# Rework of the setup block of a GNN kernel: edge-feature sums through the Gram matmul, earlier window bases, and the per-edge constant computed in a later block

A Trainium2 kernel in raw Bass, reviewed for correctness before it was run.

## The reference

~~~python
import numpy as np
import jax
import jax.numpy as jnp
def _softmax(x, axis=-1):
    return jax.nn.softmax(x, axis=axis)
def _gelu(x):
    return jax.nn.gelu(x, approximate=True)
def _silu(x):
    return jax.nn.silu(x)
def _sigmoid(x):
    return jax.nn.sigmoid(x)
def _layernorm(x, axis=-1, eps=1e-05):
    m = jnp.mean(x, axis=axis, keepdims=True)
    v = jnp.var(x, axis=axis, keepdims=True)
    return (x - m) / jnp.sqrt(v + eps)
def _scatter_add(tgt, idx, src, axis=0):
    return tgt.at[idx].add(src)
def _segment_sum(src, seg, n):
    return jax.ops.segment_sum(src, seg, n)
kernel_name = 'mk_gnn_resnorm_d1_gnn_r8_727a1e'
def setup_inputs(seed: int=0):
    np.random.seed(seed)
    _w = jnp.asarray
    def _rec_inputs():
        import jax
        import jax.numpy as jnp
        _gk = jax.random.key(seed)
        x = -0.000202 + 1 * jax.random.normal(jax.random.fold_in(_gk, 1), (12500, 128), jnp.float32)
        _s = jax.random.randint(jax.random.fold_in(_gk, 2), (100000,), 0, 12500, jnp.int32)
        _d = jax.random.randint(jax.random.fold_in(_gk, 3), (100000,), 0, 12500, jnp.int32)
        _loop = jnp.arange(12500, dtype=jnp.int32)
        src = jnp.concatenate([_s, _d, _loop])
        dst = jnp.concatenate([_d, _s, _loop])
        _o = jnp.argsort(dst, stable=True)
        src = src[_o]
        dst = dst[_o]
        edge_attr_16 = 0.00028786 + 0.999816 * jax.random.normal(jax.random.fold_in(_gk, 11), (212500, 16), jnp.float32)
        return (x, src, dst, edge_attr_16)
    x, src, dst, edge_attr_16 = _rec_inputs()
    def _L0_gnn_setup():
        import jax, jax.numpy as jnp
        import numpy as np
        BN_EPS = 1e-05
        def _bn(x, gamma, beta):
            m = jnp.mean(x, axis=0)
            v = jnp.var(x, axis=0)
            return (x - m) * jax.lax.rsqrt(v + BN_EPS) * gamma + beta
        key = jax.random.key(seed)
        ks = jax.random.split(key, 12)
        N, E, D, ED = (6250, 75000, 128, 16)
        s = lambda k, sh: jax.random.normal(k, sh, dtype=jnp.float32) * 0.05
        return {'h': jax.random.normal(ks[0], (N, D), dtype=jnp.float32), 'edge_index': jax.random.randint(ks[1], (2, E), 0, N, dtype=jnp.int64), 'edge_attr': jax.random.normal(ks[2], (E, ED), dtype=jnp.float32), 'ee_w1': s(ks[3], (ED, D)), 'ee_b1': jnp.zeros((D,), jnp.float32), 'ee_g1': jnp.ones((D,), jnp.float32), 'ee_bb1': jnp.zeros((D,), jnp.float32), 'ee_w2': s(ks[4], (D, D)), 'ee_b2': jnp.zeros((D,), jnp.float32), 'mlp_w1': s(ks[5], (D, D)), 'mlp_b1': jnp.zeros((D,), jnp.float32), 'mlp_g1': jnp.ones((D,), jnp.float32), 'mlp_bb1': jnp.zeros((D,), jnp.float32), 'mlp_w2': s(ks[6], (D, D)), 'mlp_b2': jnp.zeros((D,), jnp.float32), 'mlp_g2': jnp.ones((D,), jnp.float32), 'mlp_bb2': jnp.zeros((D,), jnp.float32)}
    _L0_gnn_all = _L0_gnn_setup()
    _L0_gnn_in = {k: v for k, v in _L0_gnn_all.items() if k in ('ee_w1', 'ee_b1', 'ee_g1', 'ee_bb1', 'ee_w2', 'ee_b2', 'mlp_w1', 'mlp_b1', 'mlp_g1', 'mlp_bb1', 'mlp_w2', 'mlp_b2', 'mlp_g2', 'mlp_bb2')}
    del _L0_gnn_all
    return {'x': x, 'src': src, 'dst': dst, 'edge_attr_16': edge_attr_16, 'L0_gnn_ee_w1': _L0_gnn_in['ee_w1'], 'L0_gnn_ee_b1': _L0_gnn_in['ee_b1'], 'L0_gnn_ee_g1': _L0_gnn_in['ee_g1'], 'L0_gnn_ee_bb1': _L0_gnn_in['ee_bb1'], 'L0_gnn_ee_w2': _L0_gnn_in['ee_w2'], 'L0_gnn_ee_b2': _L0_gnn_in['ee_b2'], 'L0_gnn_mlp_w1': _L0_gnn_in['mlp_w1'], 'L0_gnn_mlp_b1': _L0_gnn_in['mlp_b1'], 'L0_gnn_mlp_g1': _L0_gnn_in['mlp_g1'], 'L0_gnn_mlp_bb1': _L0_gnn_in['mlp_bb1'], 'L0_gnn_mlp_w2': _L0_gnn_in['mlp_w2'], 'L0_gnn_mlp_b2': _L0_gnn_in['mlp_b2'], 'L0_gnn_mlp_g2': _L0_gnn_in['mlp_g2'], 'L0_gnn_mlp_bb2': _L0_gnn_in['mlp_bb2']}
def reference(x, src, dst, edge_attr_16, L0_gnn_ee_w1, L0_gnn_ee_b1, L0_gnn_ee_g1, L0_gnn_ee_bb1, L0_gnn_ee_w2, L0_gnn_ee_b2, L0_gnn_mlp_w1, L0_gnn_mlp_b1, L0_gnn_mlp_g1, L0_gnn_mlp_bb1, L0_gnn_mlp_w2, L0_gnn_mlp_b2, L0_gnn_mlp_g2, L0_gnn_mlp_bb2):
    import jax
    import jax.numpy as jnp
    def _L0_gnn_ref(h, edge_index, edge_attr, ee_w1, ee_b1, ee_g1, ee_bb1, ee_w2, ee_b2, mlp_w1, mlp_b1, mlp_g1, mlp_bb1, mlp_w2, mlp_b2, mlp_g2, mlp_bb2):
        import jax, jax.numpy as jnp
        import numpy as np
        BN_EPS = 1e-05
        def _bn(x, gamma, beta):
            m = jnp.mean(x, axis=0)
            v = jnp.var(x, axis=0)
            return (x - m) * jax.lax.rsqrt(v + BN_EPS) * gamma + beta
        N = h.shape[0]
        src, dst = (edge_index[0], edge_index[1])
        e = jax.nn.relu(_bn(edge_attr @ ee_w1 + ee_b1, ee_g1, ee_bb1)) @ ee_w2 + ee_b2
        agg_edge = jax.ops.segment_sum(e, dst, num_segments=N)
        h = h + agg_edge
        neigh = jax.ops.segment_sum(h[src], dst, num_segments=N)
        z = h + neigh
        z = jax.nn.relu(_bn(z @ mlp_w1 + mlp_b1, mlp_g1, mlp_bb1))
        z = jax.nn.relu(_bn(z @ mlp_w2 + mlp_b2, mlp_g2, mlp_bb2))
        return z
    edge_index = jnp.stack([src, dst])
    x = _layernorm(x + _L0_gnn_ref(x, edge_index, edge_attr_16, L0_gnn_ee_w1, L0_gnn_ee_b1, L0_gnn_ee_g1, L0_gnn_ee_bb1, L0_gnn_ee_w2, L0_gnn_ee_b2, L0_gnn_mlp_w1, L0_gnn_mlp_b1, L0_gnn_mlp_g1, L0_gnn_mlp_bb1, L0_gnn_mlp_w2, L0_gnn_mlp_b2, L0_gnn_mlp_g2, L0_gnn_mlp_bb2), axis=-1)
    return x
_drawn_inputs = setup_inputs
def setup_inputs(seed=0):
    import zlib
    import numpy as np
    out = dict(_drawn_inputs(seed))
    spreads = {'L0_gnn_ee_b1': (0.0, 0.1),
     'L0_gnn_ee_g1': (1.0, 0.2),
     'L0_gnn_ee_bb1': (0.0, 0.1),
     'L0_gnn_ee_b2': (0.0, 0.1),
     'L0_gnn_mlp_b1': (0.0, 0.1),
     'L0_gnn_mlp_g1': (1.0, 0.2),
     'L0_gnn_mlp_bb1': (0.0, 0.1),
     'L0_gnn_mlp_b2': (0.0, 0.1),
     'L0_gnn_mlp_g2': (1.0, 0.2),
     'L0_gnn_mlp_bb2': (0.0, 0.1)}
    factors = {}
    for name, (base, spread) in spreads.items():
        noise = np.random.default_rng([zlib.crc32(name.encode()), seed]).standard_normal(out[name].shape)
        drawn = base * np.exp(spread * noise) if base else spread * noise
        out[name] = jnp.asarray(drawn.astype(out[name].dtype))
    for name, factor in factors.items():
        out[name] = (out[name] * factor).astype(out[name].dtype)
    return out
~~~

## The kernel before

This version passed the check below.

Parts that the change does not touch are left out, as marked.

~~~python
from contextlib import ExitStack
import numpy as np
import concourse.bass as bass
from concourse import mybir
F32, F32R, I32, BF16 = mybir.dt.float32, mybir.dt.float32r, mybir.dt.int32, mybir.dt.bfloat16
ALU = mybir.AluOpType
ACT = mybir.ActivationFunctionType
AX_X = mybir.AxisListType.X
P = 128
N, E, D, ED = 12500, 212500, 128, 16
EPS = 1e-5
GROUP_TILES = 8
GROUP_EDGES = GROUP_TILES * P
GROUPS = -(-E // GROUP_EDGES)
TILES = GROUPS * GROUP_TILES
WINDOW = 96
NEAR = 64
NARROW = 12
SPLITS = 3
BLOCKS = 100
LIST = 20
LISTS = BLOCKS // LIST
LIST_COLS = LIST * NARROW
GATHER = 6
STREAMS = 4
DENSE = 10
PAIRS = DENSE // 2
PACKS = LIST // PAIRS
MIXED_TILES = STREAMS * GATHER + DENSE
HALF_TILES = MIXED_TILES // 2
HALF_GATHER, HALF_DENSE = STREAMS // 2, DENSE // 2
ROUNDS_ALL = -(-N // NARROW)
NT = -(-(N + WINDOW) // 32) * 32
NO_NODE = 1 << 20
PAIR = 2
PARTS = 4
BODY = 4
BODIES = GROUPS // BODY
GROUP_COLS = GROUP_EDGES // PAIR
GRAM_COLS, GRAM_SLOTS = 1024, 4
GRAM_LOADS = TILES * ED // GRAM_COLS
GRAM_BODIES = GRAM_LOADS // GRAM_SLOTS
GRAM_REST = GRAM_LOADS % GRAM_SLOTS
CHUNK = 512
CHUNKS = N // CHUNK
TAIL = N - CHUNKS * CHUNK
PER = 4
BASE_ROWS = GROUPS // 2
MIXED = 48
MIXED_BODIES = MIXED // 2
REST = -(-E // P) - MIXED * MIXED_TILES
REST_GROUPS = -(-REST // GATHER)
REST_LAST = REST - (REST_GROUPS - 1) * GATHER
NEAR_GROUPS = STREAMS * MIXED
HALVES = 2 * MIXED + (REST_GROUPS + HALF_GATHER - 1) // HALF_GATHER
HALF_EDGES = HALF_TILES * P
ALL_TILES = TILES
DENSE_AT = GROUPS + HALVES * HALF_GATHER
BASES = DENSE_AT + HALVES * HALF_DENSE
BASES_KEPT = DENSE_AT + MIXED * DENSE
RING = 3
GAP = 7712
STRIDE = NT + GAP
SPLIT_AT = NT + GAP - 6912
# ... lines 65 to 71 left out
def build(nc, a):
    with ExitStack() as ctx:
        def sb(name, shape, dt=F32):
            return ctx.enter_context(nc.sbuf_tensor(name, shape, dt))
        def sem(name):
            return ctx.enter_context(nc.semaphore(name))
        table = sb("table", [P, 2, STRIDE])
        flat = table[:].rearrange("p k n -> p (k n)")
        taken = [NT, STRIDE + NT]
        def carve(k, cols, parts=P):
            taken[k] += cols
            assert taken[k] <= (k + 1) * STRIDE
            return flat[0:parts, taken[k] - cols:taken[k]]
        ea = carve(0, 4 * GROUP_COLS).rearrange("p (s n) -> p s n", s=2)
        ea_high = carve(0, 2 * GROUP_COLS).rearrange("p (s n) -> p s n", s=2).bitcast(F32R)
        ee_w1bd = carve(0, PAIR * D)
        ee_w1f = carve(0, PAIR * D)
        ee_w1high = carve(0, PAIR * D).bitcast(F32R)
        part = carve(0, GRAM_LOADS * ED).rearrange("p (n c) -> p n c", c=ED)
        part1 = carve(0, ED)
        gram1 = carve(0, ED)
        gram = carve(0, P)
        rowvec = carve(0, 3 * D).rearrange("p (k d) -> p k d", k=3)
        bnrow = carve(0, 5 * D).rearrange("p (k d) -> p k d", k=5)
        block_mask = carve(0, P)
        dst_i = carve(0, ALL_TILES).bitcast(I32)
# ... lines 98 to 101 left out
        assert NT + DENSE * MIXED <= SPLIT_AT
        h_split = flat[:, SPLIT_AT:SPLIT_AT + BLOCKS * SPLITS * D // 2].bitcast(BF16)
        rows = carve(1, 4 * GROUP_TILES * D).rearrange("p (s n) -> p s n", s=4)
        onehot = carve(1, 2 * GROUP_TILES * WINDOW).rearrange("p (s t w) -> p s t w", s=2, w=WINDOW)
        stage_x = carve(1, 4 * CHUNK).rearrange("p (s n) -> p s n", s=4)
        spare = stage_x.rearrange("p s n -> p (s n)")
        taken[1] = STRIDE + NT
        near_rows = carve(1, STREAMS * GATHER * D).rearrange("p (s n) -> p s n", s=STREAMS)
        low_match = carve(1, 2 * DENSE * P // 2).bitcast(BF16).rearrange("p (v t n) -> p v t n", v=2, t=DENSE)
        near_onehot = carve(1, 2 * GATHER * NEAR).rearrange("p (s t w) -> p s t w", s=2, w=NEAR)
        match = carve(1, DENSE * LIST_COLS // 2).bitcast(BF16).rearrange("p (k t n) -> p k t n", k=PAIRS, t=2)
        counts_odd = carve(1, LIST * P // 2).bitcast(BF16).rearrange("p (b w) -> p b w", w=P)
        ea_parts = sb("ea_parts", [P, 2, GROUP_COLS], F32R)
# ... lines 115 to 165 left out
        ps = ctx.enter_context(nc.psum_tensor("ps", [P, 8, 512], F32))
        base_dram = nc.dram_tensor("base_scratch", (BASES,), F32, kind="Internal").ap()
        h_dram = nc.dram_tensor("h_scratch", (N, D), F32, kind="Internal").ap()
        weights_in, dst_in, groups_in, base_out, base_in = (
            sem(n) for n in ("weights_in", "dst_in", "groups_in", "base_out", "base_in"))
        gram_in = [sem(f"gram_in{s}") for s in range(GRAM_SLOTS)]
        gram_summed, gram_done = sem("gram_summed"), sem("gram_done")
        base_ready, step, pe_step, cleared = sem("base_ready"), sem("step"), sem("pe_step"), sem("cleared")
        root_ready, spread = sem("root_ready"), sem("spread")
        WEIGHTS = 14 + 7
        with nc.Block() as block:
            @block.sync
            def _(sp):
                def load(s, n):
                    sp.dma_start(rows[:, s, 0:GRAM_COLS],
                                 a["edges"][:, bass.ds(n * GRAM_COLS, GRAM_COLS)]).then_inc(gram_in[s], 16)
                def reload(s, i):
                    sp.wait_ge(gram_done, i * GRAM_SLOTS + (s + 1 - GRAM_SLOTS))
                    sp.wait_ge(gram_summed, i * GRAM_SLOTS + (s + 1 - GRAM_SLOTS))
                    load(s, i * GRAM_SLOTS + s)
                for s in range(GRAM_SLOTS):
                    load(s, s)
                sp.dma_start(table[0:BASE_ROWS, 1, 0:2 * GROUP_EDGES].bitcast(I32),
                             a["dst_groups"].rearrange("(r two) e -> r (two e)", two=2)).then_inc(groups_in, 16)
                sp.dma_start(table[0:HALVES, 1, 2 * GROUP_EDGES:2 * GROUP_EDGES + HALF_EDGES].bitcast(I32),
# ... lines 191 to 198 left out
            def _(act):
# ... lines 200 to 208 left out
                for k, n in enumerate(("ee_b2", "mlp_b1", "mlp_g1", "mlp_bb1", "mlp_b2", "mlp_g2", "mlp_bb2")):
                    act.dma_start(colvec[:, k:k + 1], a[n].rearrange("(d o) -> d o", o=1)).then_inc(weights_in, 16)
                act.wait_ge(cleared, 1)
                act.activation(act_warm[:], eps[:], ACT.Sqrt)
                act.wait_ge(base_ready, 1)
                act.dma_start(base_dram[0:GROUPS].rearrange("(r two) -> r two", two=2), least[:]).then_inc(base_out, 16)
                act.dma_start(base_dram[GROUPS:DENSE_AT].rearrange("(r j) -> r j", j=HALF_GATHER),
                              least_mixed[:, 0:HALF_GATHER]).then_inc(base_out, 16)
# ... lines 217 to 219 left out
                act.dma_start(base[:], base_dram[0:BASES_KEPT].rearrange("(o g) -> o g", o=1).broadcast_to([P, BASES_KEPT])
                              ).then_inc(base_in, 16)
                act.wait_ge(pe_step, 4)
                act.activation(bnrow[:, 2, :], ps[:, 7, 0:D], ACT.Sqrt, bias=eps[:]).then_inc(root_ready, 1)
            @block.gpsimd
            def _(pool):
                pool.memset(eps[:], EPS).then_inc(cleared, 1)
                pool.memset(ones, 1.0).then_inc(cleared, 1)
                pool.memset(wide[:], 0.0).then_inc(cleared, 1)
                pool.memset(ones_bf[:], 1.0).then_inc(cleared, 1)
                pool.memset(table[:, 0, 0:NT], 0.0).then_inc(cleared, 1)
                pool.wait_ge(base_ready, 2)
                pool.memset(table[:, 1, 0:NT], 0.0).then_inc(cleared, 1)
            @block.tensor
            def _(pe):
                def gram_slot(n, s, i):
                    pe.wait_ge(gram_in[s], 16 * (i + 1))
                    for b in range(GRAM_COLS // P):
                        x = rows[:, s, b * P:(b + 1) * P]
                        mm = pe.matmul(ps[:, 0, 0:P], x, x, start=(n == 0 and b == 0), stop=True,
                                       skip_group_check=True)
                    mm.then_inc(gram_done, 1)
                for s in range(GRAM_SLOTS):
                    gram_slot(s, s, 0)
                with pe.Fori(1, GRAM_BODIES) as i:
                    for s in range(GRAM_SLOTS):
                        gram_slot(None, s, i)
                for s in range(GRAM_REST):
                    gram_slot(None, s, GRAM_BODIES)
                pe.wait_ge(cleared, 2)
                pe.wait_ge(step, 2)
                pe.wait_ge(weights_in, 16 * WEIGHTS)
                pe.matmul(ps[0:1, 1, 0:ED], ones[:, 0:1], part1, start=True, stop=True)
                pe.matmul(ps[0:ED, 2, 0:1], part1, ones[:, 0:1], start=True, stop=True)
                pe.wait_ge(spread, 3)
                pe.matmul(ps[:, 2, 8:9], ones, wide[:, 0:1], start=True, stop=False)
                pe.matmul(ps[:, 2, 8:9], ones, wide[:, 3:4], start=False, stop=True)
                pe.matmul(ps[:, 3, 0:ED], gram, fold[:], start=True, stop=True).then_inc(pe_step, 1)
                pe.wait_ge(step, 5)
                pe.matmul(ps[0:ED, 4, 0:ED], fold[:], gram1, start=True, stop=True)
                pe.matmul(ps[0:ED, 5, 0:ED], mean_row[:], mean_row[:], start=True, stop=True).then_inc(pe_step, 1)
                pe.wait_ge(step, 7)
                pe.matmul(ps[0:ED, 6, 0:D], cov[:], ee_w1, start=True, stop=True).then_inc(pe_step, 1)
                pe.wait_ge(step, 9)
                pe.matmul(ps[:, 7, 0:D], ones[0:ED, :], prod[:, 0, :], start=True, stop=True)
                pe.matmul(ps[:, 7, D:2 * D], ones[0:ED, :], prod[:, 1, :], start=True, stop=True
                          ).then_inc(pe_step, 1)
                pe.wait_ge(step, 15)
                pe.matmul(ps[:, 0, 0:1], ee_shift[0:1, :], ones[0:1, 0:1], start=True, stop=True).then_inc(pe_step, 1)
                pe.wait_ge(step, 18)
                pe.matmul(ps[:, 1, 0:1], ee_w2[:], shift_col[:], start=True, stop=True).then_inc(pe_step, 1)
            @block.vector
            def _(dve):
                steps = [0]
                def link(ins):
                    steps[0] += 1
                    ins.then_inc(step, 1)
                    dve.wait_ge(step, steps[0])
                def sum_slot(s, i):
                    dve.wait_ge(gram_in[s], 16 * (i + 1))
                    dve.tensor_reduce(part[:, bass.ds(i * GRAM_SLOTS + s, 1), :],
                                      rows[:, s, 0:GRAM_COLS].rearrange("p (n c) -> p c n", c=ED),
                                      AX_X, ALU.add).then_inc(gram_summed, 1)
                for s in range(GRAM_SLOTS):
                    sum_slot(s, 0)
                dve.wait_ge(groups_in, 32)
                groups = table[0:BASE_ROWS, 1, 0:2 * GROUP_EDGES].bitcast(I32).rearrange("r (two e) -> r two e", two=2)
                mixed = table[0:HALVES, 1, 2 * GROUP_EDGES:2 * GROUP_EDGES + HALF_EDGES].bitcast(I32)
                parts_of = ((0, HALF_GATHER, mixed[:, 0:HALF_GATHER * GATHER * P]),
                            (HALF_GATHER, HALF_GATHER + HALF_DENSE, mixed[:, HALF_GATHER * GATHER * P:]))
                for op, near, far in ((ALU.min, least, least_mixed), (ALU.max, most, most_mixed)):
                    dve.tensor_reduce(near[:], groups, AX_X, op)
                    for first, last, edges in parts_of:
                        ins = dve.tensor_reduce(far[:, first:last], edges.rearrange("r (j e) -> r j e", j=last - first),
                                                AX_X, op)
                    ins.then_inc(base_ready, 1)
                dve.wait_ge(dst_in, 16)
                dve.wait_ge(base_ready, 2)
                dve.tensor_tensor(most[:], most[:], least[:], ALU.subtract)
                dve.tensor_tensor(most_mixed[:], most_mixed[:], least_mixed[:], ALU.subtract)
                dve.tensor_copy(rel[:], dst_i).then_inc(spread, 1)
                dve.wait_ge(spread, 1)
                dve.tensor_scalar(most[:], most[:], float(WINDOW), None, ALU.is_ge)
                dve.tensor_scalar(most_mixed[:, 0:HALF_GATHER], most_mixed[:, 0:HALF_GATHER], float(NEAR), None, ALU.is_ge)
                dve.tensor_scalar(most_mixed[:, HALF_GATHER:], most_mixed[:, HALF_GATHER:], float(NARROW), None, ALU.is_ge
                                  ).then_inc(spread, 1)
                dve.wait_ge(cleared, 3)
                dve.wait_ge(spread, 2)
                dve.tensor_reduce(wide[0:BASE_ROWS, 0:1], most[:], AX_X, ALU.max)
                dve.tensor_reduce(wide[0:HALVES, 3:4], most_mixed[:], AX_X, ALU.max).then_inc(spread, 1)
                with dve.Fori(1, GRAM_BODIES) as i:
                    for s in range(GRAM_SLOTS):
                        sum_slot(s, i)
                for s in range(GRAM_REST):
                    sum_slot(s, GRAM_BODIES)
                dve.wait_ge(gram_summed, GRAM_LOADS)
                link(dve.tensor_reduce(part1, part.rearrange("p n c -> p c n"), AX_X, ALU.add))
                dve.wait_ge(gram_done, GRAM_LOADS)
                dve.wait_ge(weights_in, 16 * WEIGHTS)
                link(dve.tensor_tensor(gram, ps[:, 0, 0:P], block_mask, ALU.mult))
                dve.wait_ge(pe_step, 1)
                link(dve.tensor_scalar(mean_row[:], ps[0:1, 1, 0:ED], 1.0 / E, None, ALU.mult))
                link(dve.tensor_scalar(mean_col[:], ps[0:ED, 2, 0:1], 1.0 / E, None, ALU.mult))
                link(dve.tensor_copy(gram1, ps[:, 3, 0:ED]))
                dve.wait_ge(pe_step, 2)
                link(dve.tensor_scalar(cov1[:], ps[0:ED, 4, 0:ED], 1.0 / E, None, ALU.mult))
                link(dve.tensor_tensor(cov[:], cov1[:], ps[0:ED, 5, 0:ED], ALU.subtract))
                dve.wait_ge(pe_step, 3)
                link(dve.tensor_tensor(prod[:, 0, :], ps[0:ED, 6, 0:D], ee_w1, ALU.mult))
                link(dve.tensor_scalar(prod[:, 1, :], ee_w1, mean_col[:, 0:1], None, ALU.mult))
                dve.wait_ge(pe_step, 4)
                dve.wait_ge(root_ready, 1)
                link(dve.reciprocal(bnrow[:, 0, :], bnrow[:, 2, :]))
                link(dve.tensor_tensor(bnrow[:, 1, :], bnrow[:, 0, :], rowvec[:, 1, :], ALU.mult))
                link(dve.tensor_tensor(bnrow[:, 2, :], ps[:, 7, D:2 * D], rowvec[:, 0, :], ALU.add))
                link(dve.tensor_tensor(bnrow[:, 3, :], rowvec[:, 0, :], bnrow[:, 2, :], ALU.subtract))
                link(dve.tensor_tensor(bnrow[:, 4, :], bnrow[:, 3, :], bnrow[:, 1, :], ALU.mult))
                link(dve.tensor_tensor(ee_shift, bnrow[:, 4, :], rowvec[:, 2, :], ALU.add))
                dve.tensor_scalar(ee_negshift[:], ee_shift, -1.0, None, ALU.mult)
                link(dve.tensor_tensor(ee_w1f.rearrange("r (q d) -> r q d", q=PAIR),
                                       ee_w1bd.rearrange("r (q d) -> r q d", q=PAIR),
                                       bnrow[:, 1:2, :].broadcast_to([P, PAIR, D]), ALU.mult))
                link(dve.tensor_scalar(ee_w1high, ee_w1f, low_rows[:, 1:2], None, ALU.mult))
                dve.tensor_tensor(ee_w1parts[:], ee_w1f, ee_w1high.bitcast(F32), ALU.subtract)
                dve.wait_ge(pe_step, 5)
                link(dve.tensor_copy(shift_col[:], ps[:, 0, 0:1]))
                dve.wait_ge(pe_step, 6)
                link(dve.tensor_tensor(per_edge[:], ps[:, 1, 0:1], colvec[:, 0:1], ALU.add))
                link(dve.tensor_scalar(wide[:, 1:2], ps[:, 2, 8:9], 0.5, None, ALU.is_ge))
                link(dve.tensor_scalar(wide[:, 2:3], wide[:, 1:2], -1.0, 1.0, ALU.mult, ALU.add))
                link(dve.tensor_scalar(rounds_i[:], wide[0:1, 1:2], float(ROUNDS_ALL - 1), 1.0, ALU.mult, ALU.add))
                dve.wait_ge(base_in, 16)
                dve.tensor_scalar(base[:, GROUPS:DENSE_AT], base[:, GROUPS:DENSE_AT], wide[:, 2:3], float(NEAR),
                                  ALU.mult, ALU.subtract)
                dve.tensor_scalar(base[:, DENSE_AT:], base[:, DENSE_AT:], wide[:, 2:3], float(NARROW),
                                  ALU.mult, ALU.subtract)
                link(dve.tensor_scalar(base[:, 0:GROUPS], base[:, 0:GROUPS], wide[:, 2:3], float(WINDOW),
                                       ALU.mult, ALU.subtract))
                in_groups = rel[:, 0:TILES].rearrange("p (g t) -> p g t", t=GROUP_TILES)
                dve.tensor_copy(ps[:, 5, 0:WINDOW], iota)
                dve.tensor_tensor(in_groups, in_groups,
                                  base[:, 0:GROUPS].unsqueeze(2).broadcast_to([P, GROUPS, GROUP_TILES]), ALU.subtract)
        ea_in = [sem("ea_in0"), sem("ea_in1")]
        high_done, parts_done, features_done, clamped, onehot_done, sums_done, added, halved = (
            sem(n) for n in ("high_done", "parts_done", "features_done", "clamped", "onehot_done", "sums_done", "added",
                             "halved"))
        idx_in = [sem("idx_in0"), sem("idx_in1")]
        src_in = sem("src_in")
# ... lines 368 to 376 left out
        def open_round(windows):
            with nc.Block() as block:
# ... lines 379 to 383 left out
                def _(dve):
                    at = 0
                    for first, last, views, width in windows:
# ... lines 387 to 390 left out
                        at += last - first
        def move_base(dve, first, last, width):
            dve.tensor_scalar(base[:, first:last], base[:, first:last], float(width), None, ALU.add)
        def window_sums(dve):
            nodes = ps[:, 5, 0:WINDOW]
            def make_onehot(g, u):
                wait(dve, sums_done, g - 1)
                dve.tensor_tensor(onehot[:, u % 2],
                                  nodes.unsqueeze(1).broadcast_to([P, GROUP_TILES, WINDOW]),
                                  rel[:, bass.ds(g * GROUP_TILES, GROUP_TILES)].unsqueeze(2)
                                  .broadcast_to([P, GROUP_TILES, WINDOW]), ALU.is_equal).then_inc(onehot_done, 1)
            def clamp(g, u):
                dve.wait_ge(features_done, g + 1)
# ... lines 404 to 409 left out
            def add_window(g, u):
# ... lines 411 to 415 left out
                dve.tensor_tensor(here, here, made, ALU.add
                                  ).then_inc(added, 1)
            def body(i, last=False):
                for u in range(BODY):
                    if not (last and u == BODY - 1):
# ... lines 421 to 431 left out
        with nc.Fori(0, rounds):
            open_round([(0, GROUPS, [rel[:, 0:TILES]], WINDOW)])
            with nc.Block() as block:
# ... lines 435 to 461 left out
                def _(pool):
                    def split(i, u):
                        wait(pool, features_done, i * BODY + (u - 1))
                        pool.wait_ge(high_done, i * BODY + u + 1)
                        pool.tensor_tensor(ea_parts[:, u % 2, :],
                                           ea[:, u // 2, (u % 2) * GROUP_COLS:(u % 2 + 1) * GROUP_COLS],
                                           ea_high[:, u % 2, :].bitcast(F32), ALU.subtract).then_inc(parts_done, 1)
                    def halve(i, u):
                        pool.wait_ge(onehot_done, i * BODY + u + 1)
                        wait(pool, sums_done, i * BODY + (u - 1))
                        pool.tensor_tensor(halves[:, u % 2], onehot[:, u % 2, 0:GROUP_TILES // 2],
                                           onehot[:, u % 2, GROUP_TILES // 2:], ALU.add).then_inc(halved, 1)
                    def body(i, last=False):
                        for u in range(BODY):
                            if not (last and u == BODY - 1):
# ... lines 477 to 484 left out
                def _(pe):
                    def features(g, u):
                        wait(pe, clamped, g - 1)
                        pe.wait_ge(parts_done, g + 1)
                        for pair in range(GROUP_TILES // PAIR):
                            mm = pe.matmul(ps[:, 2 * (u % 2) + pair // 2, (pair % 2) * PAIR * D:(pair % 2 + 1) * PAIR * D],
                                           ea_parts[:, u % 2, pair * P:(pair + 1) * P], ee_w1parts[:],
                                           start=True, stop=True)
                        mm.then_inc(features_done, 1)
                    def sums(g, u):
                        wait(pe, added, g - 1)
# ... lines 496 to 501 left out
                        for t in range(GROUP_TILES):
                            mm = pe.matmul(ps[:, 4 + 2 * (u % 2), 0:WINDOW], rows[:, u % 2, t * D:(t + 1) * D],
                                           onehot[:, u % 2, t, :], start=(t == 0), stop=(t == GROUP_TILES - 1))
                        mm.then_inc(sums_done, 1)
                    def body(i, last=False):
                        for u in range(BODY):
                            g = i * BODY + u
# ... lines 509 to 567 left out
        with nc.Block() as block:
            @block.sync
            def _(sp):
                def load(c, s, n):
                    wait(sp, h_ready, c - 3)
                    sp.dma_start(stage_x[:, s % 4, 0:n], a["x_t"][:, bass.ds(c * CHUNK, n)]).then_inc(x_in[s % 4], 16)
                def store(c, s, n):
                    sp.wait_ge(h_copied, c + 1)
                    sp.dma_start(rows_of(h_dram, c, n), staged_rows[0:n // PER, s % 4, :]).then_inc(h_out[s % 4], 16)
                sp.dma_start(wide_iota, a["iota"]).then_inc(wide_iota_in, 16)
                lagging(sp, [load] + 4 * [between] + [store], slots=8)
                for s in range(4):
                    sp.wait_ge(h_out[s], 16 * (CHUNKS // 4 + (s == 0)))
            @block.tensor
            def _(pe):
                def project(c, s, n):
                    wait(pe, h_half, c - 3)
                    pe.matmul(ps[:, s % 4, 0:n], ee_w2[:], table[:, 0, bass.ds(c * CHUNK, n)], start=True, stop=True
                              ).then_inc(projected, 1)
                def turn_h(c, s, n):
                    pe.wait_ge(h_ready, c + 1)
                    wait(pe, high_kept, c - 3)
                    wait(pe, rest_ready, c - 3)
                    turn(pe, 4 + s % 4, staged_h[:, s % 4, :], CHUNK).then_inc(turned, 1)
                lagging(pe, [project, between, turn_h], slots=8)
            @block.vector
            def _(dve):
                def combine(c, s, n):
                    dve.wait_ge(projected, c + 1)
                    wait(dve, turned, c - 3)
                    wait(dve, h_kept, c - 3)
# ... lines 599 to 607 left out
                                      ).then_inc(h_ready, 1)
                def rest(c, s, n):
                    dve.wait_ge(high_kept, c + 1)
                    wait(dve, low_kept, c - 3)
                    dve.tensor_tensor(in_blocks(rests[s % 4]), in_blocks(ps[:, 4 + s % 4, :]), splits_of(c, 0),
                                      ALU.subtract).then_inc(rest_ready, 1)
                in_groups = rel[:, 0:TILES].rearrange("p (g t) -> p g t", t=GROUP_TILES)
                dve.tensor_tensor(in_groups, in_groups,
                                  base[:, 0:GROUPS].unsqueeze(2).broadcast_to([P, GROUPS, GROUP_TILES]), ALU.add
                                  ).then_inc(bits, 1)
                dve.wait_ge(bits, 1)
                near_base = base[:, GROUPS:GROUPS + NEAR_GROUPS].rearrange("p (h j) -> p h j", j=HALF_GATHER)
                dense_base = base[:, DENSE_AT:].rearrange("p (h t) -> p h t", t=HALF_DENSE)
                for j in range(HALF_GATHER):
                    dve.tensor_tensor(gathered_rel[:, :, j, :], gathered_rel[:, :, j, :], near_base[:, :, j:j + 1]
                                      .broadcast_to([P, 2 * MIXED, GATHER]), ALU.subtract)
                dve.tensor_tensor(dense_rel, dense_rel, dense_base, ALU.subtract)
                for r in range(REST_GROUPS):
# ... lines 626 to 643 left out
            def _(act):
                def keep(c, s, n):
                    act.wait_ge(h_ready, c + 1)
                    act.copy(table[:, 0, bass.ds(c * CHUNK, n)], staged_h[:, s % 4, 0:n]).then_inc(h_kept, 1)
                def copy_rows(c, s, n):
                    act.wait_ge(turned, c + 1)
# ... lines 650 to 653 left out
        LIST_BANKS, PACK_BANKS = (1, 2, 3), (5, 7)
        LISTED = LISTS * PAIRS
# ... lines 656 to 659 left out
        with nc.Fori(0, rounds):
            open_round([(GROUPS, DENSE_AT, [gathered_rel[:, :, j, :] for j in range(HALF_GATHER)] + [rest_rel], NEAR),
                        (DENSE_AT, BASES_KEPT, [dense_rel], NARROW)])
            with nc.Block() as block:
# ... lines 664 to 704 left out
                def _(pe):
                    def list_pair(s, v, c, k):
# ... lines 707 to 709 left out
                        for t in range(2):
                            mm = pe.matmul(ps[:, LIST_BANKS[p % RING], t * LIST_COLS:(t + 1) * LIST_COLS],
                                           low_match[:, v, 2 * k + t, :], match[:, k, t, :], start=True, stop=True)
                        mm.then_inc(listed, 1)
                    def pack(s, v, c, k):
                        if k == 0:
# ... lines 716 to 724 left out
                        if k == PAIRS - 1:
                            mm.then_inc(packed, 1)
                    def sums(g, u, s, tiles=GATHER):
                        wait(pe, added, g - 1)
                        pe.wait_ge(onehot_done, g + 1)
                        pe.wait_ge(gathered[u], s * (16 * GATHER) + 16 * tiles)
                        for t in range(tiles):
                            mm = pe.matmul(ps[:, 4 + 2 * (u % 2), 0:NEAR], near_rows[:, u, t * D:(t + 1) * D],
                                           near_onehot[:, u % 2, t, :], start=(t == 0), stop=(t == tiles - 1))
                        mm.then_inc(sums_done, 1)
                    def fold(s, v):
                        pe.wait_ge(splits_summed, s + 1)
                        pe.matmul(ps[:, PACK_BANKS[v], SPLITS * D:(SPLITS + 1) * D], quarters, ident[:],
                                  start=True, stop=True).then_inc(folded, 1)
                    def body(i, first=False):
                        for v in range(2):
                            s = i * 2 + v
# ... lines 742 to 782 left out
                def _(dve):
# ... lines 784 to 807 left out
                    def add_window(g, u, denses):
# ... lines 809 to 812 left out
                        here = table[:, 0, bass.ds(at, NEAR)]
                        dve.tensor_tensor(here, here, ps[:, 4 + 2 * (u % 2), 0:NEAR], ALU.add).then_inc(added, 1)
                    def add_dense(s, v, t, windows):
                        at = dve.value_load(base_i[0:1, bass.ds(s * DENSE + (DENSE_AT - GROUPS + t), 1)], min_val=0, max_val=N)
# ... lines 817 to 823 left out
                    def sum_splits(s, v):
                        dve.wait_ge(packed, (s + 1) * LISTS)
                        wait(dve, folded, s)
                        dve.tensor_reduce(quarters, ps[:, PACK_BANKS[v], 0:SPLITS * D].rearrange("p (k d) -> p d k", k=SPLITS),
                                          AX_X, ALU.add).then_inc(splits_summed, 1)
                    def unit(s, v, first=False, last=False):
                        for c in range(LISTS):
                            if c == 0 and not last:
# ... lines 832 to 840 left out
                            for k in range(PAIRS):
# ... lines 842 to 847 left out
                                if c in (2, 3) and not first:
                                    add_dense(s - 1, 1 - v, (c - 2) * PAIRS + k, s * STREAMS + c)
                    def body(i, first=False, last=False):
                        for v in range(2):
                            unit(i * 2 + v, v, first and v == 0, last and v == 1)
# ... lines 853 to 856 left out
                    dve.tensor_scalar(bits_of[0], src_dense, 2, P - 1, ALU.arith_shift_right, ALU.bitwise_and)
                    dve.tensor_scalar(bits_of[1], src_dense, 9, None, ALU.arith_shift_right).then_inc(prepared, 1)
                    dve.wait_ge(prepared, 1)
                    dve.tensor_copy(src_low, bits_of[0]).then_inc(prepared, 1)
                    dve.tensor_scalar(key, bits_of[1], float(PER * NARROW), None, ALU.mult)
                    dve.wait_ge(prepared, 2)
                    dve.tensor_scalar(bits_of[0], src_dense, PER - 1, None, ALU.bitwise_and).then_inc(prepared, 1)
                    dve.wait_ge(prepared, 3)
                    dve.scalar_tensor_tensor(key, bits_of[0], float(NARROW), key, ALU.mult, ALU.add
# ... lines 866 to 869 left out
                    dve.wait_ge(prepared, 4)
                    dve.tensor_scalar(t1, dense_rel, float(NARROW), None, ALU.is_lt).then_inc(prepared, 1)
                    dve.wait_ge(prepared, 5)
                    dve.scalar_tensor_tensor(t2, dense_rel, 0.0, t1, ALU.is_ge, ALU.mult)
                    dve.scalar_tensor_tensor(key_of, dense_rel, 1.0, key_of, ALU.add, ALU.add).then_inc(prepared, 1)
                    dve.wait_ge(prepared, 6)
                    dve.tensor_tensor(key_of, key_of, t2, ALU.mult).then_inc(prepared, 1)
                    dve.wait_ge(prepared, 7)
                    dve.tensor_scalar(key_of, key_of, 1.0, None, ALU.subtract).then_inc(prepared, 1)
                    dve.wait_ge(prepared, 8)
                    for some in counts:
                        ins = dve.memset(some[:, :, DENSE * NARROW:], 0.0)
                    ins.then_inc(padded_counts, 1)
                    make_keys(0, 0)
                    for k in range(PAIRS):
# ... lines 885 to 905 left out
        BANKS = 8
        staged_out, staged_relu = rows[:, :, 0:CHUNK], rows[:, :, CHUNK:2 * CHUNK]
        for layer in range(2):
            weight, bias = (mlp_w1, 1) if layer == 0 else (mlp_w2, 4)
            source, out = (z, y1) if layer == 0 else (y1, y2)
            with nc.Block() as block:
                @block.tensor
                def _(pe, layer=layer, weight=weight, source=source):
                    def dense(c, s, n):
# ... lines 915 to 917 left out
                        moving = staged_relu[:, s % 4, 0:n] if layer else source[:, bass.ds(c * CHUNK, n)]
                        pe.matmul(ps[:, s, 0:n], weight[:], moving, start=True, stop=True).then_inc(made[layer], 1)
                    over_chunks(pe, dense, slots=BANKS)
                @block.scalar
                def _(act, layer=layer, bias=bias, source=source, out=out):
# ... lines 923 to 926 left out
                    def keep(c, s, n):
# ... lines 928 to 930 left out
                        act.activation(out[:, bass.ds(c * CHUNK, n)], ps[:, s, 0:n], ACT.Identity,
                                       bias=colvec[:, bias:bias + 1]).then_inc(kept[layer][s % 2], 2)
                    lagging(act, [relu, between, keep] if layer else [keep], slots=BANKS)
                    act.wait_ge(ready[layer], 1)
# ... lines 935 to 937 left out
                def _(dve, layer=layer, bias=bias, out=out):
                    def keep(c, s, n):
# ... lines 940 to 942 left out
                        dve.tensor_scalar(out[:, bass.ds(c * CHUNK, n)], ps[:, s, 0:n],
                                          colvec[:, bias:bias + 1], None, ALU.add).then_inc(kept[layer][1], 2)
                    def measure(c, s, n):
                        dve.wait_ge(kept[layer][s % 2], by_parity(c, s))
                        dve.bn_stats(bn_parts[:, bass.ds(c, 1), :].rearrange("p o s -> p (o s)"),
                                     out[:, bass.ds(c * CHUNK, n)]).then_inc(stats[layer], 1)
                    lagging(dve, [keep, measure] if layer else [measure], slots=BANKS)
                    dve.wait_ge(stats[layer], CHUNKS + 1)
                    k = [0]
                    def link(ins):
                        k[0] += 1
                        ins.then_inc(ready[layer], 1)
                        dve.wait_ge(ready[layer], k[0])
                    link(dve.bn_aggr(bn_out[:, layer, :], bn_parts[:]))
# ... lines 957 to 969 left out
        with nc.Block() as block:
            @block.sync
            def _(sp):
                def load(c, s, n):
                    wait(sp, residual, c - 3)
                    sp.dma_start(stage_x[:, s % 4, 0:n], a["x_t"][:, bass.ds(c * CHUNK, n)]).then_inc(xr_in[s % 4], 16)
                def store(c, s, n):
                    sp.wait_ge(normed[s % 2], by_parity(c, s))
# ... lines 978 to 1056 left out
def kernel(x, src, dst, edge_attr_16, L0_gnn_ee_w1, L0_gnn_ee_b1, L0_gnn_ee_g1, L0_gnn_ee_bb1, L0_gnn_ee_w2,
# ... lines 1058 to 1089 left out
    arrays = {
# ... lines 1091 to 1096 left out
        "list_from": laid(np.tile(np.arange(LISTS, dtype=np.float32) * LIST_COLS, (P, 1))),
# ... lines 1098 to 1107 left out
        "ident": eye, "iota": laid(np.tile(np.arange(LIST_COLS, dtype=np.float32), (P, 1))),
        "block_mask": laid(np.kron(np.eye(P // ED, dtype=np.float32), np.ones((ED, ED), np.float32))),
        "fold": laid(np.tile(np.eye(ED, dtype=np.float32), (P // ED, 1))),
    }
    nc = bacc.Bacc("TRN2", target_bir_lowering=False, num_devices=1)
    aps = {n: nc.dram_tensor(f"in_{n}", v.shape, mybir.dt.from_np(v.dtype), kind="ExternalInput").ap()
           for n, v in arrays.items()}
    aps["out"] = nc.dram_tensor("out_0", (N, D), F32, kind="ExternalOutput").ap()
# ... lines 1116 to 1119 left out
~~~

## The change

The column sums of the edge features move from VectorE reductions to TensorE: each 128-column block of the loaded features gets an extra column of ones, so the Gram matmul also yields the sums in column 128. VectorE, freed from those reductions, works out the span check, the round count and the window bases while the Gram matmuls are still running. The product of `ee_w2` with the shift, and `per_edge` made from it, move to the start of the projection block, the first place that needs them. This shortens the serial chain at the end of the setup block.

~~~diff
--- before.py
+++ after.py
@@ -37,8 +37,9 @@
 BODY = 4
 BODIES = GROUPS // BODY
 GROUP_COLS = GROUP_EDGES // PAIR
 GRAM_COLS, GRAM_SLOTS = 1024, 4
+GRAM_BLOCKS = GRAM_COLS // P
 GRAM_LOADS = TILES * ED // GRAM_COLS
 GRAM_BODIES = GRAM_LOADS // GRAM_SLOTS
 GRAM_REST = GRAM_LOADS % GRAM_SLOTS
 CHUNK = 512
@@ -86,10 +87,9 @@
         ea_high = carve(0, 2 * GROUP_COLS).rearrange("p (s n) -> p s n", s=2).bitcast(F32R)
         ee_w1bd = carve(0, PAIR * D)
         ee_w1f = carve(0, PAIR * D)
         ee_w1high = carve(0, PAIR * D).bitcast(F32R)
-        part = carve(0, GRAM_LOADS * ED).rearrange("p (n c) -> p n c", c=ED)
-        part1 = carve(0, ED)
+        column_sums = carve(0, 1)
         gram1 = carve(0, ED)
         gram = carve(0, P)
         rowvec = carve(0, 3 * D).rearrange("p (k d) -> p k d", k=3)
         bnrow = carve(0, 5 * D).rearrange("p (k d) -> p k d", k=5)
@@ -104,8 +104,10 @@
         rows = carve(1, 4 * GROUP_TILES * D).rearrange("p (s n) -> p s n", s=4)
         onehot = carve(1, 2 * GROUP_TILES * WINDOW).rearrange("p (s t w) -> p s t w", s=2, w=WINDOW)
         stage_x = carve(1, 4 * CHUNK).rearrange("p (s n) -> p s n", s=4)
         spare = stage_x.rearrange("p s n -> p (s n)")
+        taken[1] = STRIDE + NT
+        gram_rows = carve(1, GRAM_SLOTS * GRAM_BLOCKS * (P + 1)).rearrange("p (s b w) -> p s b w", s=GRAM_SLOTS, w=P + 1)
         taken[1] = STRIDE + NT
         near_rows = carve(1, STREAMS * GATHER * D).rearrange("p (s n) -> p s n", s=STREAMS)
         low_match = carve(1, 2 * DENSE * P // 2).bitcast(BF16).rearrange("p (v t n) -> p v t n", v=2, t=DENSE)
         near_onehot = carve(1, 2 * GATHER * NEAR).rearrange("p (s t w) -> p s t w", s=2, w=NEAR)
@@ -168,21 +170,22 @@
         h_dram = nc.dram_tensor("h_scratch", (N, D), F32, kind="Internal").ap()
         weights_in, dst_in, groups_in, base_out, base_in = (
             sem(n) for n in ("weights_in", "dst_in", "groups_in", "base_out", "base_in"))
         gram_in = [sem(f"gram_in{s}") for s in range(GRAM_SLOTS)]
-        gram_summed, gram_done = sem("gram_summed"), sem("gram_done")
+        gram_done, ones_set, wide_ready, edge_made = (
+            sem(n) for n in ("gram_done", "ones_set", "wide_ready", "edge_made"))
         base_ready, step, pe_step, cleared = sem("base_ready"), sem("step"), sem("pe_step"), sem("cleared")
         root_ready, spread = sem("root_ready"), sem("spread")
         WEIGHTS = 14 + 7
         with nc.Block() as block:
             @block.sync
             def _(sp):
                 def load(s, n):
-                    sp.dma_start(rows[:, s, 0:GRAM_COLS],
-                                 a["edges"][:, bass.ds(n * GRAM_COLS, GRAM_COLS)]).then_inc(gram_in[s], 16)
+                    sp.dma_start(gram_rows[:, s, :, 0:P],
+                                 a["edges"][:, bass.ds(n * GRAM_COLS, GRAM_COLS)].rearrange("p (b w) -> p b w", w=P)
+                                 ).then_inc(gram_in[s], 16)
                 def reload(s, i):
                     sp.wait_ge(gram_done, i * GRAM_SLOTS + (s + 1 - GRAM_SLOTS))
-                    sp.wait_ge(gram_summed, i * GRAM_SLOTS + (s + 1 - GRAM_SLOTS))
                     load(s, i * GRAM_SLOTS + s)
                 for s in range(GRAM_SLOTS):
                     load(s, s)
                 sp.dma_start(table[0:BASE_ROWS, 1, 0:2 * GROUP_EDGES].bitcast(I32),
@@ -222,8 +225,9 @@
                 act.wait_ge(pe_step, 4)
                 act.activation(bnrow[:, 2, :], ps[:, 7, 0:D], ACT.Sqrt, bias=eps[:]).then_inc(root_ready, 1)
             @block.gpsimd
             def _(pool):
+                pool.memset(gram_rows[:, :, :, P:], 1.0).then_inc(ones_set, 1)
                 pool.memset(eps[:], EPS).then_inc(cleared, 1)
                 pool.memset(ones, 1.0).then_inc(cleared, 1)
                 pool.memset(wide[:], 0.0).then_inc(cleared, 1)
                 pool.memset(ones_bf[:], 1.0).then_inc(cleared, 1)
@@ -233,28 +237,28 @@
             @block.tensor
             def _(pe):
                 def gram_slot(n, s, i):
                     pe.wait_ge(gram_in[s], 16 * (i + 1))
-                    for b in range(GRAM_COLS // P):
-                        x = rows[:, s, b * P:(b + 1) * P]
-                        mm = pe.matmul(ps[:, 0, 0:P], x, x, start=(n == 0 and b == 0), stop=True,
-                                       skip_group_check=True)
+                    for b in range(GRAM_BLOCKS):
+                        mm = pe.matmul(ps[:, 0, 0:P + 1], gram_rows[:, s, b, 0:P], gram_rows[:, s, b, :],
+                                       start=(n == 0 and b == 0), stop=True, skip_group_check=True)
                     mm.then_inc(gram_done, 1)
+                pe.wait_ge(ones_set, 1)
                 for s in range(GRAM_SLOTS):
                     gram_slot(s, s, 0)
                 with pe.Fori(1, GRAM_BODIES) as i:
                     for s in range(GRAM_SLOTS):
                         gram_slot(None, s, i)
+                pe.wait_ge(cleared, 2)
+                pe.wait_ge(spread, 3)
+                pe.matmul(ps[:, 6, 0:1], ones, wide[:, 0:1], start=True, stop=False)
+                pe.matmul(ps[:, 6, 0:1], ones, wide[:, 3:4], start=False, stop=True).then_inc(wide_ready, 1)
                 for s in range(GRAM_REST):
                     gram_slot(None, s, GRAM_BODIES)
-                pe.wait_ge(cleared, 2)
                 pe.wait_ge(step, 2)
                 pe.wait_ge(weights_in, 16 * WEIGHTS)
-                pe.matmul(ps[0:1, 1, 0:ED], ones[:, 0:1], part1, start=True, stop=True)
-                pe.matmul(ps[0:ED, 2, 0:1], part1, ones[:, 0:1], start=True, stop=True)
-                pe.wait_ge(spread, 3)
-                pe.matmul(ps[:, 2, 8:9], ones, wide[:, 0:1], start=True, stop=False)
-                pe.matmul(ps[:, 2, 8:9], ones, wide[:, 3:4], start=False, stop=True)
+                pe.matmul(ps[0:1, 1, 0:ED], column_sums, fold[:], start=True, stop=True)
+                pe.matmul(ps[0:ED, 2, 0:1], fold[:], column_sums, start=True, stop=True)
                 pe.matmul(ps[:, 3, 0:ED], gram, fold[:], start=True, stop=True).then_inc(pe_step, 1)
                 pe.wait_ge(step, 5)
                 pe.matmul(ps[0:ED, 4, 0:ED], fold[:], gram1, start=True, stop=True)
                 pe.matmul(ps[0:ED, 5, 0:ED], mean_row[:], mean_row[:], start=True, stop=True).then_inc(pe_step, 1)
@@ -265,24 +269,15 @@
                 pe.matmul(ps[:, 7, D:2 * D], ones[0:ED, :], prod[:, 1, :], start=True, stop=True
                           ).then_inc(pe_step, 1)
                 pe.wait_ge(step, 15)
                 pe.matmul(ps[:, 0, 0:1], ee_shift[0:1, :], ones[0:1, 0:1], start=True, stop=True).then_inc(pe_step, 1)
-                pe.wait_ge(step, 18)
-                pe.matmul(ps[:, 1, 0:1], ee_w2[:], shift_col[:], start=True, stop=True).then_inc(pe_step, 1)
             @block.vector
             def _(dve):
                 steps = [0]
                 def link(ins):
                     steps[0] += 1
                     ins.then_inc(step, 1)
                     dve.wait_ge(step, steps[0])
-                def sum_slot(s, i):
-                    dve.wait_ge(gram_in[s], 16 * (i + 1))
-                    dve.tensor_reduce(part[:, bass.ds(i * GRAM_SLOTS + s, 1), :],
-                                      rows[:, s, 0:GRAM_COLS].rearrange("p (n c) -> p c n", c=ED),
-                                      AX_X, ALU.add).then_inc(gram_summed, 1)
-                for s in range(GRAM_SLOTS):
-                    sum_slot(s, 0)
                 dve.wait_ge(groups_in, 32)
                 groups = table[0:BASE_ROWS, 1, 0:2 * GROUP_EDGES].bitcast(I32).rearrange("r (two e) -> r two e", two=2)
                 mixed = table[0:HALVES, 1, 2 * GROUP_EDGES:2 * GROUP_EDGES + HALF_EDGES].bitcast(I32)
                 parts_of = ((0, HALF_GATHER, mixed[:, 0:HALF_GATHER * GATHER * P]),
@@ -306,18 +301,27 @@
                 dve.wait_ge(cleared, 3)
                 dve.wait_ge(spread, 2)
                 dve.tensor_reduce(wide[0:BASE_ROWS, 0:1], most[:], AX_X, ALU.max)
                 dve.tensor_reduce(wide[0:HALVES, 3:4], most_mixed[:], AX_X, ALU.max).then_inc(spread, 1)
-                with dve.Fori(1, GRAM_BODIES) as i:
-                    for s in range(GRAM_SLOTS):
-                        sum_slot(s, i)
-                for s in range(GRAM_REST):
-                    sum_slot(s, GRAM_BODIES)
-                dve.wait_ge(gram_summed, GRAM_LOADS)
-                link(dve.tensor_reduce(part1, part.rearrange("p n c -> p c n"), AX_X, ALU.add))
+                dve.wait_ge(wide_ready, 1)
+                dve.tensor_scalar(wide[:, 1:2], ps[:, 6, 0:1], 0.5, None, ALU.is_ge).then_inc(spread, 1)
+                dve.wait_ge(spread, 4)
+                dve.tensor_scalar(wide[:, 2:3], wide[:, 1:2], -1.0, 1.0, ALU.mult, ALU.add).then_inc(spread, 1)
+                dve.tensor_scalar(rounds_i[:], wide[0:1, 1:2], float(ROUNDS_ALL - 1), 1.0, ALU.mult, ALU.add)
+                dve.wait_ge(base_in, 16)
+                dve.wait_ge(spread, 5)
+                for first, last, width in ((DENSE_AT, BASES_KEPT, NARROW), (GROUPS, DENSE_AT, NEAR), (0, GROUPS, WINDOW)):
+                    ins = dve.tensor_scalar(base[:, first:last], base[:, first:last], wide[:, 2:3], float(width),
+                                            ALU.mult, ALU.subtract)
+                ins.then_inc(spread, 1)
+                dve.wait_ge(spread, 6)
+                in_groups = rel[:, 0:TILES].rearrange("p (g t) -> p g t", t=GROUP_TILES)
+                dve.tensor_tensor(in_groups, in_groups,
+                                  base[:, 0:GROUPS].unsqueeze(2).broadcast_to([P, GROUPS, GROUP_TILES]), ALU.subtract)
                 dve.wait_ge(gram_done, GRAM_LOADS)
                 dve.wait_ge(weights_in, 16 * WEIGHTS)
                 link(dve.tensor_tensor(gram, ps[:, 0, 0:P], block_mask, ALU.mult))
+                link(dve.tensor_copy(column_sums, ps[:, 0, P:P + 1]))
                 dve.wait_ge(pe_step, 1)
                 link(dve.tensor_scalar(mean_row[:], ps[0:1, 1, 0:ED], 1.0 / E, None, ALU.mult))
                 link(dve.tensor_scalar(mean_col[:], ps[0:ED, 2, 0:1], 1.0 / E, None, ALU.mult))
                 link(dve.tensor_copy(gram1, ps[:, 3, 0:ED]))
@@ -327,8 +331,9 @@
                 dve.wait_ge(pe_step, 3)
                 link(dve.tensor_tensor(prod[:, 0, :], ps[0:ED, 6, 0:D], ee_w1, ALU.mult))
                 link(dve.tensor_scalar(prod[:, 1, :], ee_w1, mean_col[:, 0:1], None, ALU.mult))
                 dve.wait_ge(pe_step, 4)
+                dve.tensor_copy(ps[:, 5, 0:WINDOW], iota)
                 dve.wait_ge(root_ready, 1)
                 link(dve.reciprocal(bnrow[:, 0, :], bnrow[:, 2, :]))
                 link(dve.tensor_tensor(bnrow[:, 1, :], bnrow[:, 0, :], rowvec[:, 1, :], ALU.mult))
                 link(dve.tensor_tensor(bnrow[:, 2, :], ps[:, 7, D:2 * D], rowvec[:, 0, :], ALU.add))
@@ -342,24 +347,8 @@
                 link(dve.tensor_scalar(ee_w1high, ee_w1f, low_rows[:, 1:2], None, ALU.mult))
                 dve.tensor_tensor(ee_w1parts[:], ee_w1f, ee_w1high.bitcast(F32), ALU.subtract)
                 dve.wait_ge(pe_step, 5)
                 link(dve.tensor_copy(shift_col[:], ps[:, 0, 0:1]))
-                dve.wait_ge(pe_step, 6)
-                link(dve.tensor_tensor(per_edge[:], ps[:, 1, 0:1], colvec[:, 0:1], ALU.add))
-                link(dve.tensor_scalar(wide[:, 1:2], ps[:, 2, 8:9], 0.5, None, ALU.is_ge))
-                link(dve.tensor_scalar(wide[:, 2:3], wide[:, 1:2], -1.0, 1.0, ALU.mult, ALU.add))
-                link(dve.tensor_scalar(rounds_i[:], wide[0:1, 1:2], float(ROUNDS_ALL - 1), 1.0, ALU.mult, ALU.add))
-                dve.wait_ge(base_in, 16)
-                dve.tensor_scalar(base[:, GROUPS:DENSE_AT], base[:, GROUPS:DENSE_AT], wide[:, 2:3], float(NEAR),
-                                  ALU.mult, ALU.subtract)
-                dve.tensor_scalar(base[:, DENSE_AT:], base[:, DENSE_AT:], wide[:, 2:3], float(NARROW),
-                                  ALU.mult, ALU.subtract)
-                link(dve.tensor_scalar(base[:, 0:GROUPS], base[:, 0:GROUPS], wide[:, 2:3], float(WINDOW),
-                                       ALU.mult, ALU.subtract))
-                in_groups = rel[:, 0:TILES].rearrange("p (g t) -> p g t", t=GROUP_TILES)
-                dve.tensor_copy(ps[:, 5, 0:WINDOW], iota)
-                dve.tensor_tensor(in_groups, in_groups,
-                                  base[:, 0:GROUPS].unsqueeze(2).broadcast_to([P, GROUPS, GROUP_TILES]), ALU.subtract)
         ea_in = [sem("ea_in0"), sem("ea_in1")]
         high_done, parts_done, features_done, clamped, onehot_done, sums_done, added, halved = (
             sem(n) for n in ("high_done", "parts_done", "features_done", "clamped", "onehot_done", "sums_done", "added",
                              "halved"))
@@ -585,11 +574,13 @@
                     pe.matmul(ps[:, s % 4, 0:n], ee_w2[:], table[:, 0, bass.ds(c * CHUNK, n)], start=True, stop=True
                               ).then_inc(projected, 1)
                 def turn_h(c, s, n):
                     pe.wait_ge(h_ready, c + 1)
+                    pe.wait_ge(edge_made, 2)
                     wait(pe, high_kept, c - 3)
                     wait(pe, rest_ready, c - 3)
                     turn(pe, 4 + s % 4, staged_h[:, s % 4, :], CHUNK).then_inc(turned, 1)
+                pe.matmul(ps[:, 7, 0:1], ee_w2[:], shift_col[:], start=True, stop=True).then_inc(edge_made, 1)
                 lagging(pe, [project, between, turn_h], slots=8)
             @block.vector
             def _(dve):
                 def combine(c, s, n):
@@ -610,13 +601,16 @@
                     dve.wait_ge(high_kept, c + 1)
                     wait(dve, low_kept, c - 3)
                     dve.tensor_tensor(in_blocks(rests[s % 4]), in_blocks(ps[:, 4 + s % 4, :]), splits_of(c, 0),
                                       ALU.subtract).then_inc(rest_ready, 1)
+                dve.wait_ge(edge_made, 1)
+                dve.tensor_tensor(per_edge[:], ps[:, 7, 0:1], colvec[:, 0:1], ALU.add).then_inc(edge_made, 1)
                 in_groups = rel[:, 0:TILES].rearrange("p (g t) -> p g t", t=GROUP_TILES)
                 dve.tensor_tensor(in_groups, in_groups,
                                   base[:, 0:GROUPS].unsqueeze(2).broadcast_to([P, GROUPS, GROUP_TILES]), ALU.add
                                   ).then_inc(bits, 1)
                 dve.wait_ge(bits, 1)
+                dve.wait_ge(edge_made, 2)
                 near_base = base[:, GROUPS:GROUPS + NEAR_GROUPS].rearrange("p (h j) -> p h j", j=HALF_GATHER)
                 dense_base = base[:, DENSE_AT:].rearrange("p (h t) -> p h t", t=HALF_DENSE)
                 for j in range(HALF_GATHER):
                     dve.tensor_tensor(gathered_rel[:, :, j, :], gathered_rel[:, :, j, :], near_base[:, :, j:j + 1]
~~~

## The check

The check is the build for the chip, then a run in the instruction-level simulator with its race detector on. The run must end, and the outputs must be finite and agree with the reference within bounds. The ways it can end:

A. it passes
B. a data race: two accesses to the same memory (SBUF, PSUM or DRAM) that nothing orders, a PSUM bank conflict among them
C. a semaphore race: a wait that different increments can meet, or an increment or clear that is not ordered with a wait and can change what the wait sees
D. deadlock or hang: instructions wait on each other for ever, whether the build finds the cycle, the simulator stops, or the run times out
E. NaN or inf turns up in an output or on the way
F. wrong values: finite, but they differ from the reference by more than the check allows
G. a read of memory that was never written or still holds another tile's data, or an access out of bounds
H. the build refuses the kernel: no space, an operand or instruction that the hardware rules do not allow, or a check of the builder such as low-precision accumulation
I. the chip stops the program with an error

## The review, before the run

**gram_rows.** It takes 4·8·129 = 4128 columns from `STRIDE + NT`, within the 7712 available. It overlays `rows` (4096 columns) and the first 32 columns of `onehot`. Both are used only in later blocks. `spare` starts at column 5632, so anything placed there is clear.

The DMA writes `gram_rows[:, s, :, 0:P]` and Pool writes only `[:, :, :, P:]`. The two are unordered and interleave at a stride of 129, but no byte is shared. PE waits for `ones_set` and `gram_in[s]`. Reloads wait for `gram_done >= 4i+s-3`, which covers the last reader now that VectorE no longer reads the slots.

**Gram counts.** `GRAM_LOADS` is 26 and `gram_done` reaches 4 + 5·4 + 2 = 26, as VectorE waits. Only the first matmul has `start`. Every matmul writes columns 0..128 of bank 0, so column 128 accumulates like the others. The output is 516 bytes, inside one bank.

**Sums.** `column_sums` is [128,1]. `column_sums` against `fold` gives [1,16], and `fold` against `column_sums` gives [16,1]. Both match the old `part1` results, and PE waits for `weights_in` before reading `fold`.

**step and pe_step.** `gram` is 1, `column_sums` 2, `gram1` 5, `cov` 7, `prod` 9, `ee_shift` 15 and `shift_col` 18. PE's remaining waits of 2, 5, 7, 9 and 15 still name the right producers. `pe_step` now ends at 5, and the shown wait for 6 has been removed.

**Possible cycle.** PE now waits for `spread` 3 before the last two Gram slots. VectorE reaches 3 from the destination loads and Pool's clears, without any Gram result. SP's final reloads need `gram_done` 21 and 22, and PE has already made 24. VectorE then waits for `wide_ready` and `base_in`. ACT issues the `base` load before its wait for `pe_step` 4. No cycle is found.

**spread.** Only VectorE increments it, in order, from 1 to 6. Each new dependency has a wait: 4 before `wide[:, 1:2]` is read, 5 before `wide[:, 2:3]` scales `base`, 6 before `rel` uses `base`. PE reads columns 0 and 3 of `wide` while VectorE writes only 1 and 2. The clear of `wide` reaches PE through VectorE's `cleared` 3 wait.

**PSUM.** Bank 6 holds the span check. VectorE reads it long before `step` 7 lets PE write bank 6 again. While VectorE reads bank 6, PE writes bank 0. The early `iota` copy into bank 5 follows VectorE's own read of that bank for `cov`. After that PE writes only bank 0 in this block, so `iota` survives.

**per_edge.** PE writes bank 7 and increments `edge_made`. VectorE waits for 1, writes `per_edge` and increments again. It waits for 2 before the chunk work that follows. Projection uses banks 0 to 3. `turn_h`, which reaches bank 7 at chunk 3, waits for `edge_made` 2. VectorE gets to its increment without needing any `turn_h`, so this does not hang. The block is outside the `Fori` over rounds, so the counts happen once. `shift_col` is indexed like the separately allocated tensors; if it lay in `stage_x`, the block's loads into `stage_x` would overwrite it.

**Layout.** Removing 432 columns and adding one shifts later `carve(0, …)` views by an odd number of fp32 words. The Trainium skill's SBUF page asks only for element alignment, so 4-byte starts are legal. These views lie past `SPLIT_AT` both before and after, so the overlay with `h_split` is as it was.

**Numerics.** The column sums use the fp32 matmul path that already carried the Gram matrix. The means are small, and a different summation order does not matter.

**Least trusted.** The concurrent, interleaved DMA and `memset` on `gram_rows` come first. They are disjoint, but a detector that took bounding ranges would object. Placements in the omitted lines come second.

A 88%, B 4%, C 1%, D 2%, E 0.5%, F 2%, G 1%, H 1%, I 0.5%

Forecast: A

## The result

The version passed the check. It also gave the right result on a Trainium2 chip.

## Why

The change moves work across engines and earlier in time. It passes because each moved access still has a wait, or a disjoint range, behind it.

**Gram slots.** `gram_rows[:, s, :, 0:P]` is written by the load, and Pool's `memset(gram_rows[:, :, :, P:], 1.0)` writes only column 128 of each block. The two run with no order between them, but share no byte. PE waits for both, through `pe.wait_ge(ones_set, 1)` and the slot's `gram_in`. A memset over whole blocks would have raced the loads. The passing run shows that the race detector accepted this interleaved pattern.

Dropping the `gram_summed` wait from `reload` is safe because every `sum_slot` went too, leaving PE as the only reader. Slot `s` of trip `i` waits for `gram_done` at 4i+s-3, exactly the count after that slot's previous use. One surviving VectorE reduction would have been left unguarded.

**The open accumulation group.** Bank 0 accumulates over 26 loads, and the span matmuls now sit between load 24 and the last two. One of them has `start=True`. The Trainium skill's page "PSUM — Partial Sum Buffer" says that such a matmul clears the written-bits of the bank it writes, and only that bank. The output is `ps[:, 6, 0:1]`, so bank 0 keeps its bits. In bank 0 the partial sums would have been overwritten by the next load's matmul. The first Gram matmul writes all 129 columns, so column 128 starts cleanly as well.

**No cycle around the middle of the Gram.** In code order PE finishes 24 loads, then waits for `spread` 3, then takes the last two. VectorE reaches `spread` 3 before any wait on `gram_done`. Its needs are the destination loads and `cleared` 3, which Pool supplies before its own wait for `base_ready` 2. SP's last reloads need counts 21 and 22, which PE has already given. Placing VectorE's wait for `gram_done` 26 ahead of the span reductions would have made the two engines wait on each other.

**Bank 6 and bank 5.** VectorE reads bank 6 before its first `link`. PE writes that bank again only after `step` 7. The copy of `iota` into bank 5 follows `pe.wait_ge(step, 7)` in effect, because `pe_step` 4 comes later, and VectorE has by then read bank 5 for `cov`. PE afterwards writes only bank 0 in this block. Copied before `pe_step` 2, `iota` could have been overwritten by the `mean_row` product.

**Counters.** `gram` and `column_sums` are links 1 and 2, so the later waits of 5, 7, 9 and 15 keep their meaning. `spread` is raised by VectorE alone, from 1 to 6, and each new read of `wide` or `base` has its wait. The increment for 6 rides on the last of three updates, which is the range `rel` reads.

**per_edge.** PE writes bank 7 and raises `edge_made` to 1. VectorE waits, reads, and raises it to 2. `turn_h` waits for 2 before it can reach bank 7. VectorE's increment depends on no `turn_h`.

**Values.** Contracting with ones gives the same column sums up to rounding, and `fold` adds the eight 16-column parts.

Each slip named here is reasoned and not run. The evidence does not show which waits are strictly needed. `turn_h` also waits for `h_ready`, which may already imply the `edge_made` wait.

## On a chip

A simulator pass leaves open the timing of the real engines: the Trainium skill's page "PSUM — Partial Sum Buffer" says the chip does not arbitrate simultaneous access by two engines to one bank and quadrant but raises an error, and that mistaken written-bits give wrong numbers silently. Here the chip also gave the right result, which answers this for the timing of that run.

## The review in hindsight

The forecast was right. What decided it was counting semaphores and placing both engines in code order: "SP's final reloads need `gram_done` 21 and 22, and PE has already made 24", together with the check that VectorE reaches `spread` 3 without any Gram result. That closed the new chance of a deadlock between PE and VectorE in the middle of the Gram; the earlier `base_in` wait and the `edge_made` wait were further chances, and the review checked them from the order of ACT's `base` load and of `turn_h`.

The place given least trust, the interleaved load and `memset` on `gram_rows`, was harmless; the disjoint columns were enough for the detector.

There are two real gaps. The review says "Only the first matmul has `start`", which is true of the Gram matmuls. It did not ask what the `start=True` of the span check does in the middle of the open Gram group. The bank index in `ps[:, 6, 0:1]` answers that, since bank 0 keeps its bits. Also, "a different summation order does not matter" was asserted without numbers; the run supports it.

## What to carry to other kernels

When a matmul with `start` is moved between the matmuls of an open accumulation group, check that its output lies in another bank, since it clears the written-bits of its whole bank over the quadrants it writes. When a reader of a ring of buffers is removed, count the reload waits again against the readers that remain. When a wait is moved ahead of other work, place all the engines involved in code order and check with numbers that the awaited signal needs, directly or through another engine, nothing that comes after the wait.
